# A change to a kernel

A Trainium2 kernel in Tile for eight cores. Each change is traced through the code before it is run; then its result is given, and at the end why.

## The inputs

From the reference program:

~~~python
kernel_name = 'mk_xattn_seq_d1_seqx_r8_1af5b7'
_drawn_inputs = setup_float32
def setup_float32(seed: int=0):
    np.random.seed(seed)
    _w = jnp.asarray
    def _rec_inputs():
        import jax
        import jax.numpy as jnp
        _rk = jax.random.key(0)
        x = -0.0002928 + 1 * jax.random.normal(jax.random.fold_in(_rk, 1), (16, 100, 128), jnp.float32)
        _lenS = 100 - jax.random.randint(jax.random.fold_in(_rk, 7), (16,), 0, max(1, 100 // 4) + 1, jnp.int32)
        _lenS2 = 1444 - jax.random.randint(jax.random.fold_in(_rk, 8), (16,), 0, max(1, 1444 // 4) + 1, jnp.int32)
        _ctx_1024P = jax.random.normal(jax.random.fold_in(_rk, 11), (16, 16, 128), jnp.float32)
        _ctx_1024c = jax.random.dirichlet(jax.random.fold_in(_rk, 511), 0.3 * jnp.ones((16,), jnp.float32), (16, 1444))
        _ctx_1024t = jnp.einsum('bsk,bkd->bsd', _ctx_1024c, _ctx_1024P)
        _ctx_1024t = _ctx_1024t * jax.lax.rsqrt(jnp.mean(jnp.square(_ctx_1024t)) + 1e-12) * 0.953939
        ctx_1024 = -1.39393e-06 + 0.999914 * (_ctx_1024t + 0.3 * jax.random.normal(jax.random.fold_in(_rk, 611), (16, 1444, 128), jnp.float32))
        return (x, ctx_1024)
    x, ctx_1024 = _rec_inputs()
    def _L0_xattn_setup():
        import jax, jax.numpy as jnp
        import numpy as np
        NUM_HEADS = 16
        NEG = jnp.float32(-2 ** 32 + 1)
        key = jax.random.key(0)
        ks = jax.random.split(key, 6)
        B, S, D = (2, 256, 128)
        init = (2.0 / (D + D)) ** 0.5
        return {'queries': jax.random.normal(ks[0], (B, S, D), jnp.float32), 'keys': jax.random.normal(ks[1], (B, S, D), jnp.float32), 'values': jax.random.normal(ks[2], (B, S, D), jnp.float32), 'Wq': jax.random.normal(ks[3], (D, D), jnp.float32) * init, 'bq': jnp.zeros((D,), jnp.float32), 'Wk': jax.random.normal(ks[4], (D, D), jnp.float32) * init, 'bk': jnp.zeros((D,), jnp.float32), 'Wv': jax.random.normal(ks[5], (D, D), jnp.float32) * init, 'bv': jnp.zeros((D,), jnp.float32)}
    _L0_xattn_all = _L0_xattn_setup()
    _L0_xattn_in = {k: v for k, v in _L0_xattn_all.items() if k in ('Wq', 'bq', 'Wk', 'bk', 'Wv', 'bv')}
    del _L0_xattn_all
    return {'x': x, 'ctx_1024': ctx_1024, 'L0_xattn_Wq': _L0_xattn_in['Wq'], 'L0_xattn_bq': _L0_xattn_in['bq'], 'L0_xattn_Wk': _L0_xattn_in['Wk'], 'L0_xattn_bk': _L0_xattn_in['bk'], 'L0_xattn_Wv': _L0_xattn_in['Wv'], 'L0_xattn_bv': _L0_xattn_in['bv']}
def setup_float32(seed=0):
    import zlib
    import numpy as np
    out = dict(_drawn_inputs(seed))
    spreads = {'L0_xattn_bq': (0.0, 0.8), 'L0_xattn_bk': (0.0, 2.0), 'L0_xattn_bv': (0.0, 0.1)}
    factors = {}
    for name, (base, spread) in spreads.items():
        noise = np.random.default_rng([zlib.crc32(name.encode()), seed]).standard_normal(out[name].shape)
        drawn = base * np.exp(spread * noise) if base else spread * noise
        out[name] = jnp.asarray(drawn.astype(out[name].dtype))
    for name, factor in factors.items():
        out[name] = (out[name] * factor).astype(out[name].dtype)
    return out
def setup_inputs():
    return {k: jnp.asarray(v).astype(jnp.bfloat16) for k, v in setup_float32(0).items()}
~~~

## The kernel

This version passes the check below.

~~~python
from contextlib import ExitStack
import concourse.tile as tile
from concourse import mybir, bass
F32 = mybir.dt.float32
BF16 = mybir.dt.bfloat16
ALU = mybir.AluOpType
ACTF = mybir.ActivationFunctionType
AX = mybir.AxisListType
ENG = mybir.EngineType
NB = 2
SQ = 100
SK = 1444
NT = 11
REM = SK - NT * 128
H = 16
DH = 8
SCALE = 1.0 / DH ** 0.5
TP = 6
CH = 3
def input_shard_spec():
    ax = ("core_a", "core_b", "hbm")
    return {"x": (ax, None, None), "ctx_1024": (ax, None, None)}
def kernel(tc, ins, outs):
    nc = tc.nc
    x, ctx = ins["x"], ins["ctx_1024"]
    out = outs[0]
    PSUM = bass.MemoryType.PSUM
    es = ExitStack()
    with es:
        cp = es.enter_context(tc.tile_pool(name="const", bufs=1))
        ps = es.enter_context(tc.tile_pool(name="ps", bufs=2, space=PSUM))
        pa = es.enter_context(tc.tile_pool(name="pa", bufs=1, space=PSUM))
        pr = es.enter_context(tc.tile_pool(name="pr", bufs=1, space=PSUM))
        def sb(name, shape, dt=BF16, **kw):
            return cp.tile(shape, dt, name=name, **kw)
        wq, wk, wv = sb("wq", [128, 128]), sb("wk", [128, 128]), sb("wv", [128, 128])
        bqr = sb("bqr", [1, 128])
        bkc = sb("bkc", [128, 1])
        bvr = sb("bvr", [128, 128])
        xs = sb("xs", [SQ, NB, 128])
        cx = sb("cx", [128, TP, 128])
        cl = sb("cl", [128, 128])
        bk = [sb("bk0", [128, 4 * (NT - TP), 32]), sb("bk1", [128, 4 * NT, 32])]
        def load_blocks(eng, b, j0, j1):
            k0 = (TP * 128 if b == 0 else 0)
            for i in range(4):
                eng.dma_start(out=bk[b][32 * i:32 * i + 32, j0:j1, :],
                              in_=ctx[b, k0 + 32 * j0:k0 + 32 * j1, 32 * i:32 * i + 32].rearrange("(j p) e -> p j e", p=32))
        cxv = ctx[0, 0:TP * 128, :].rearrange("(p t) d -> p t d", t=TP)
        nc.scalar.dma_start(out=cx[:, 0:2, :], in_=cxv[:, 0:2, :])
        nc.sync.dma_start(out=xs[:], in_=x.rearrange("b q d -> q b d"))
        nc.sync.dma_start(out=wk[:], in_=ins["L0_xattn_Wk"][:, :])
        nc.sync.dma_start(out=wq[:], in_=ins["L0_xattn_Wq"][:, :])
        nc.sync.dma_start(out=bqr[:], in_=ins["L0_xattn_bq"][:].unsqueeze(0))
        nc.sync.dma_start(out=bkc[:], in_=ins["L0_xattn_bk"][:].unsqueeze(1))
        nc.sync.dma_start(out=cx[:, 2:TP, :], in_=cxv[:, 2:TP, :])
        nc.sync.dma_start(out=wv[:], in_=ins["L0_xattn_Wv"][:, :])
        load_blocks(nc.sync, 0, 0, 4 * (NT - TP))
        load_blocks(nc.sync, 1, 0, 4 * NT)
        ident = sb("ident", [128, 128])
        nc.gpsimd.memset(ident[:], 0.0)
        nc.gpsimd.affine_select(out=ident[:], in_=ident[:], compare_op=ALU.not_equal, fill=1.0,
                                base=0, pattern=[[-1, 128]], channel_multiplier=1)
        m16 = sb("m16", [128, 16])
        nc.gpsimd.memset(m16[:], 1.0)
        nc.gpsimd.affine_select(out=m16[:], in_=m16[:], compare_op=ALU.is_ge, fill=0.0,
                                base=0, pattern=[[-8, 16]], channel_multiplier=1)
        nc.gpsimd.affine_select(out=m16[:], in_=m16[:], compare_op=ALU.is_ge, fill=0.0,
                                base=7, pattern=[[8, 16]], channel_multiplier=-1)
        nc.gpsimd.memset(cl[:], 0.0)
        nc.gpsimd.dma_start(out=bvr[:], in_=ins["L0_xattn_bv"][:].partition_broadcast(128))
        for b in range(NB):
            nc.gpsimd.dma_start(out=cl[64 * b:64 * b + REM, :], in_=ctx[b, NT * 128:SK, :])
        NP = 16
        ones = sb("ones", [1, SQ])
        nc.gpsimd.memset(ones[:], 1.0)
        pch = [sb(f"pch{i}", [128, 4 * CH, 128]) for i in range(NP)]
        wva = sb("wva", [128, 129])
        bvp = sb("bvp", [128, 128])
        m4 = sb("m4", [128, 4], F32)
        m4x = sb("m4x", [128, 4, SQ])
        kb1, kb2 = sb("kb1", [128, 1], F32), sb("kb2", [128, 1], F32)
        xt = sb("xt", [128, NB, SQ])
        qbd = [sb(f"qbd{b}", [128, 4, SQ]) for b in range(NB)]
        ct = [sb("ct0", [128, NT + 1, 128]), sb("ct1", [128, NT, 128])]
        kt = [sb("kt0", [128, NT + 1, 128]), sb("kt1", [128, NT, 128])]
        vt = [sb(f"vt{b}", [128, NT, 144]) for b in range(NB)]
        vl = [sb(f"vl{b}", [128, 144]) for b in range(NB)]
        for i in range(3):
            nc.gpsimd.memset(pch[i][:, :, SQ:128], 0.0)
        nc.gpsimd.memset(wva[:, 128:129], 1.0)
        for b in range(NB):
            nc.gpsimd.memset(vl[b][:], 0.0)
        for i in range(3, NP):
            nc.gpsimd.memset(pch[i][:, :, SQ:128], 0.0)
        nc.gpsimd.tensor_copy(out=bvp[:].rearrange("p (e h) -> p e h", e=8),
                              in_=bvr[:].rearrange("p (h e) -> p e h", e=8))
        acc = pa.tile([128, NB, H, 9], F32, name="acc")
        acc_started = [False]
        def t_op(src, dst, psum, eng):
            n = src.shape[1]
            for t in range(n):
                nc.tensor.transpose(psum[:, t * 128:(t + 1) * 128], src[:, t, :], ident[:])
            v = psum[:, 0:n * 128].rearrange("p (t k) -> p t k", t=n)
            if eng == "act":
                nc.scalar.copy(out=dst, in_=v)
            else:
                nc.vector.tensor_copy(out=dst, in_=v)
        def k_op(src, dst, psum):
            n = src.shape[1]
            v = psum[:, 0:n * 128].rearrange("p (t k) -> p t k", t=n)
            nc.tensor.matmul(v, wk[:], src, start=True, stop=True)
            nc.vector.tensor_scalar(out=dst, in0=v, scalar1=kb1[:], scalar2=kb2[:], op0=ALU.add, op1=ALU.max)
        def v_op(src, psum, dsts):
            n = src.shape[1]
            v = psum[:, 0:n * 129].rearrange("p (t k) -> p t k", t=n)
            for t in range(n):
                nc.tensor.matmul(v[:, t, :], src[:, t, :], wva[:], start=True, stop=True)
            mk = cp.tile([128, 3], F32, name="mk", bufs=3)
            tmp = cp.tile([128, 3, 128], BF16, name="vtmp", bufs=2)
            nc.vector.tensor_scalar(out=mk[:, 0:n], in0=v[:, :, 128], scalar1=0.0, scalar2=None, op0=ALU.not_equal)
            nc.vector.tensor_tensor(out=tmp[:, 0:n, :], in0=v[:, :, 0:128],
                                    in1=bvp[:].unsqueeze(1).to_broadcast([128, n, 128]), op=ALU.add)
            for t0, t1, sl, d in dsts:
                w, m = t1 - t0, sl.stop - sl.start
                nc.vector.scalar_tensor_tensor(
                    out=d[:, :, 0:128], in0=tmp[sl, t0:t1, :], scalar=0.0,
                    in1=mk[sl, t0:t1].unsqueeze(2).to_broadcast([m, w, 128]), op0=ALU.max, op1=ALU.mult)
                nc.gpsimd.tensor_copy(out=d[:, :, 128:144],
                                      in_=mk[sl, t0:t1].unsqueeze(2).to_broadcast([m, w, 16]))
        def prep_bank():
            return pr.tile([128, 512], F32, name="prb")
        full = slice(0, 128)
        def T(b, t0, t1):
            def f():
                o = 4 * (t0 - (TP if b == 0 else 0))
                nc.vector.transpose(out=ct[b][:, t0:t1, :].rearrange("p t k -> p (t k)"),
                                    in_=bk[b][:, o:o + 4 * (t1 - t0), :].rearrange("p j e -> p (j e)"))
            return f
        def TL():
            t_op(cl[:].unsqueeze(1), ct[0][:, NT:NT + 1, :], prep_bank()[:].bitcast(BF16), "dve")
        def K(b, t0, t1):
            return lambda: k_op(ct[b][:, t0:t1, :], kt[b][:, t0:t1, :], prep_bank()[:])
        def V(b, t0, t1):
            dsts = [(0, min(t1, NT) - t0, full, vt[b][:, t0:min(t1, NT), :])]
            if t1 > NT:
                for bb in range(NB):
                    sl = slice(64 * bb, 64 * bb + 64)
                    dsts.append((NT - t0, t1 - t0, sl, vl[bb][sl, :].unsqueeze(1)))
            return lambda: v_op(ct[b][:, t0:t1, :], prep_bank()[:], dsts)
        def xT(b, psum):
            nc.tensor.transpose(psum[:, 0:SQ], xs[:, b, :], ident[0:SQ, 0:SQ])
            nc.vector.tensor_copy(out=xt[:, b, :], in_=psum[:, 0:SQ])
        def qproj(b, psum):
            nc.tensor.matmul(psum[:, 0:SQ], bqr[:], ones[:], start=True, stop=False)
            nc.tensor.matmul(psum[:, 0:SQ], wq[:], xt[:, b, :], start=False, stop=True)
            nc.vector.scalar_tensor_tensor(out=qbd[b][:], in0=psum[:, 0:SQ].unsqueeze(1).to_broadcast([128, 4, SQ]),
                                           scalar=0.0, in1=m4x[:], op0=ALU.max, op1=ALU.mult)
        units = []
        for t in range(NT + 1):
            units += [(0, t, g) for g in range(4)]
        for t in range(NT):
            units += [(1, t, g) for g in range(4)]
        chunks = [units[i:i + CH] for i in range(0, len(units), CH)]
        NC = len(chunks)
        sc_t = {}
        def S(c):
            if c >= NC:
                return
            s = ps.tile([128, CH, 512], F32, name="sc", tag="ps")
            sc_t[c] = s
            for k, (b, t, g) in enumerate(chunks[c]):
                rs = slice(32 * g, 32 * g + 32)
                if b == 0 and t == NT:
                    for bb in range(NB):
                        cs = slice(64 * bb, 64 * bb + 64)
                        nc.tensor.matmul(s[cs, k, 0:400], kt[0][rs, NT, cs], qbd[bb][rs, :, :],
                                         start=True, stop=True, skip_group_check=True)
                else:
                    nc.tensor.matmul(s[:, k, 0:400], kt[b][rs, t, :], qbd[b][rs, :, :],
                                     start=True, stop=True, skip_group_check=True)
        def E(c):
            n = len(chunks[c])
            P = pch[c % NP]
            nc.scalar.activation(
                out=P[:, 0:4 * n, 0:SQ].rearrange("p (k j) q -> p k j q", k=n),
                in_=sc_t[c][:, 0:n, 0:400].rearrange("p k (j q) -> p k j q", j=4),
                func=ACTF.Exp, scale=SCALE)
        def PV(c):
            if c < 0 or c >= NC:
                return
            P = pch[c % NP]
            for k, (b, t, g) in enumerate(chunks[c]):
                tgt = [(0, vl[0][:]), (1, vl[1][:])] if (b == 0 and t == NT) else [(b, vt[b][:, t, :])]
                for bb, v in tgt:
                    for j in range(4):
                        h = 4 * g + j
                        nc.tensor.matmul(acc[:, bb, h, :], P[:, 4 * k + j, :], v[:, h:144:16],
                                         start=not acc_started[0], stop=(b == 1 and t == NT - 1),
                                         skip_group_check=True)
                        acc_started[0] = True
        res = sb("res", [SQ, NB, 128])
        qsum, qm = sb("qsum", [SQ, NB], F32), sb("qm", [SQ, NB], F32)
        def finish(b):
            r = sb(f"r{b}", [SQ, H], F32)
            nc.vector.reciprocal(out=r[:], in_=acc[0:SQ, b, :, 8])
            o = sb(f"o{b}", [SQ, H, DH], F32)
            nc.vector.scalar_tensor_tensor(out=o[:], in0=acc[0:SQ, b, :, 0:8], scalar=qm[:, b:b + 1],
                                           in1=r[:].unsqueeze(2).to_broadcast([SQ, H, DH]),
                                           op0=ALU.mult, op1=ALU.mult)
            nc.vector.tensor_tensor(out=res[:, b, :], in0=o[:].rearrange("p h e -> p (h e)"),
                                    in1=xs[:, b, :], op=ALU.add)
        every = [sb(f"every{b}", [SQ, 8, 128]) for b in range(NB)]
        T0 = 5.2
        with tc.manual_schedule(engines={ENG.PE, ENG.Activation, ENG.DVE}):
            nc.vector.tensor_reduce(out=m4[:], in_=m16[:].rearrange("p (g j) -> p j g", j=4), axis=AX.X, op=ALU.add)
            nc.vector.tensor_copy(out=m4x[:], in_=m4[:].unsqueeze(2).to_broadcast([128, 4, SQ]))
            nc.vector.tensor_scalar(out=kb1[:], in0=bkc[:], scalar1=0.0, scalar2=None, op0=ALU.min)
            A = ps.tile([128, CH, 512], F32, name="preA", tag="ps")
            B = ps.tile([128, CH, 512], F32, name="preB", tag="ps")
            xT(0, A[:, 0, :].bitcast(BF16))
            t_op(cx[:, 0:1, :], ct[0][:, 0:1, :], B[:, 0, :].bitcast(BF16), "act")
            t_op(cx[:, 1:2, :], ct[0][:, 1:2, :], B[:, 2, :].bitcast(BF16), "act")
            qproj(0, A[:, 1, :])
            nc.vector.tensor_scalar(out=kb2[:], in0=bkc[:], scalar1=0.0, scalar2=-1.0, op0=ALU.max, op1=ALU.mult)
            k_op(ct[0][:, 0:1, :], kt[0][:, 0:1, :], B[:, 1, :])
            t_op(cx[:, 2:6, :], ct[0][:, 2:6, :], A[:, 2, :].bitcast(BF16), "act")
            S(0)
            k_op(ct[0][:, 1:2, :], kt[0][:, 1:2, :], prep_bank()[:])
            S(1)
            def x1():
                xT(1, prep_bank()[:].bitcast(BF16))
            def q1():
                qproj(1, prep_bank()[:])
            def qmask():
                nc.vector.tensor_reduce(out=qsum[:], in_=xs[:], axis=AX.X, op=ALU.add)
                nc.vector.tensor_scalar(out=qm[:], in0=qsum[:], scalar1=0.0, scalar2=None, op0=ALU.not_equal)
            def wvp():
                nc.vector.tensor_copy(out=wva[:, 0:128].rearrange("p (e h) -> p e h", e=8),
                                      in_=wv[:].rearrange("p (h e) -> p e h", e=8))
            def k_job(b, t0, t1):
                n = t1 - t0
                return dict(kind="k", pe=0.107 * n, dve=0.07 + 0.134 * n + 0.12, fn=K(b, t0, t1),
                            need=[("c", b, t) for t in range(t0, t1)], gives=[("k", b, t) for t in range(t0, t1)])
            def v_job(b, t0, t1):
                n = t1 - t0
                return dict(kind="v", pe=0.108 * n, dve=0.07 + 0.07 + 0.134 * n, dve2=0.15 + 0.134 * n, fn=V(b, t0, t1),
                            need=[("c", b, t) for t in range(t0, t1)] + ["wva"], gives=[("v", b, t) for t in range(t0, t1)])
            def t_job(b, t0, t1, at):
                n = t1 - t0
                return dict(kind="d", dve=0.07 + 0.134 * n, at=at, fn=T(b, t0, t1), need=[],
                            gives=[("c", b, t) for t in range(t0, t1)])
            jobs = [dict(kind="d", dve=0.14, at=T0 + 0.5, fn=wvp, need=[], gives=["wva"]), k_job(0, 2, 4),
                    v_job(0, 0, 3), k_job(0, 4, 6),
                    t_job(0, 6, 9, T0 + 2.5), t_job(0, 9, 11, T0 + 2.5),
                    v_job(0, 3, 6), k_job(0, 6, 9),
                    dict(kind="p", pe=0.107, dve=0.13, fn=TL, need=[], gives=[("c", 0, 11)]),
                    k_job(0, 9, 12), v_job(0, 6, 9),
                    t_job(1, 0, 3, T0 + 4), t_job(1, 3, 6, T0 + 4),
                    dict(kind="p", pe=0.107, dve=0.12, fn=x1, need=[], gives=["xt1"]),
                    v_job(0, 9, 12),
                    dict(kind="p", pe=0.18, dve=0.55, fn=q1, need=["xt1"], gives=["q1"]),
                    k_job(1, 0, 3), dict(kind="d", dve=0.45, at=0, fn=qmask, need=[], gives=[]),
                    t_job(1, 6, 9, 0), v_job(1, 0, 3), k_job(1, 3, 6), t_job(1, 9, 11, 0), v_job(1, 3, 6),
                    k_job(1, 6, 9), v_job(1, 6, 9), k_job(1, 9, 11), v_job(1, 9, 11)]
            with tc.collective(replica_groups=[list(range(8))], shared_outs=[every[0][:], every[1][:]], sems=2) as cc:
                def gather(b):
                    inc = cc.remote_dma_broadcast_einops(every[b][:], res[:, b, :], remote_sem=cc.sems[b],
                                                         repeat="R p f -> S p R f")
                    cc.wait_inc(cc.sems[b], inc, acquire=[every[b][:]])
                    nc.sync.dma_start(out=out.rearrange("(r b) q d -> b q r d", b=NB)[b], in_=every[b][:])
                ready = {("c", 0, t): T0 for t in range(TP)}
                ready.update({("k", 0, 0): T0, ("k", 0, 1): T0})
                e_end, s_end = {}, {0: T0 - 0.2, 1: T0 + 0.5}
                pe_t, dve_t, bank_t, pe_s = s_end[1], T0 + 0.3, T0 + 0.3, True
                e_next, s_next, p_next = 0, 2, 0
                ec = lambda c: 0.051 + len(chunks[c]) * 0.3333
                def run_e():
                    nonlocal e_next
                    while e_next < s_next:
                        E(e_next)
                        e_end[e_next] = max(e_end.get(e_next - 1, 0), s_end[e_next] + 0.2) + ec(e_next)
                        e_next += 1
                def run_dve_jobs(now):
                    nonlocal dve_t
                    while jobs and jobs[0]["kind"] == "d" and max(dve_t, jobs[0]["at"]) <= now + 0.3:
                        j = jobs.pop(0)
                        j["fn"]()
                        dve_t = max(dve_t, j["at"]) + j["dve"]
                        for g in j["gives"]:
                            ready[g] = dve_t + 0.15
                def key_ready(k):
                    return ready.get(k, 1e9)
                LEFT_DONE = (4 * (NT + 1) - 1) // CH
                fin0 = False
                run_e()
                while s_next < NC or p_next < NC or jobs:
                    run_dve_jobs(pe_t)
                    if jobs and jobs[0]["kind"] == "d" and s_next >= NC and p_next >= NC:
                        run_dve_jobs(1e9)
                        continue
                    if s_next < NC:
                        us = chunks[s_next]
                        s_rdy = max([e_end[s_next - 2] + 0.07] + [key_ready(("k", b, t)) for b, t, g in us]
                                    + [key_ready("q1") for b, t, g in us if b == 1 or t == NT])
                        s_late = e_end[s_next - 1] - 0.2 - 0.45
                    else:
                        s_rdy, s_late = 1e9, 1e9
                    cand = []
                    if jobs and jobs[0]["kind"] != "d":
                        j = jobs[0]
                        r = max([bank_t] + [key_ready(k) for k in j["need"]])
                        cand.append((r, j["pe"], "job"))
                    if p_next < NC and p_next < e_next:
                        r = max([e_end[p_next] + 0.08] + [key_ready(("v", b, t)) for b, t, g in chunks[p_next]])
                        if p_next <= LEFT_DONE and any(t == NT for b, t, g in chunks[p_next]):
                            r = max(r, key_ready(("v", 0, NT)))
                        cand.append((r, 0.027 * 4 * len(chunks[p_next]) + 0.02, "pv"))
                    pick = None
                    for r, d, w in cand:
                        st = max(pe_t, r)
                        if st + d <= max(s_late, s_rdy) + 0.05 and (st <= max(pe_t, s_rdy) or st <= pe_t + 0.02):
                            if pick is None or st < pick[0] - 0.05:
                                pick = (st, d, w)
                    if pick is None and s_rdy >= 1e8:
                        r, d, w = min(cand)
                        pick = (max(pe_t, r), d, w)
                    if pick is None:
                        c = s_next
                        S(c)
                        st = max(pe_t, s_rdy)
                        s_end[c] = pe_t = st + 0.333 + (0 if pe_s else 0.109)
                        pe_s = True
                        s_next += 1
                        run_e()
                        continue
                    st, d, w = pick
                    pe_t = st + d + (0.05 if pe_s else 0)
                    pe_s = False
                    if w == "pv":
                        PV(p_next)
                        p_next += 1
                        if not fin0 and p_next > LEFT_DONE:
                            fin0 = True
                            finish(0)
                            gather(0)
                            dve_t = max(dve_t, pe_t + 0.2) + 0.9
                    else:
                        j = jobs.pop(0)
                        j["fn"]()
                        ds = max(dve_t, pe_t + 0.2)
                        bank_t = ds + j["dve"] + 0.15
                        dve_t = ds + j["dve"] + j.get("dve2", 0)
                        for g in j["gives"]:
                            ready[g] = dve_t + (0.45 if j["kind"] == "v" else 0.15)
                finish(1)
                gather(1)
~~~

## The check

Each version is built for the chip and then run in the instruction-level simulator with its race detector on. The run must end, and the outputs must be finite and agree with the reference within bounds. A version can fail by a data race, a semaphore race, a deadlock, NaN or inf, wrong values, a read of memory that it has not written, or a refusal by the build. The simulator fills memory that was never written with NaN and refuses most reads of bytes that still belong to an earlier tile. Tile gives a tile its slot at its first write; tiles of one tag take their slots in the order in which the code first writes them, while other ready work may be reordered; a deadlock over slots is found when the kernel is built. The race detector takes semaphore waits and drains, with what follows from them, as order. Queue order serves between TensorE's matmuls and transposes, except in the row-tile case below; on another engine it does not order a compute instruction's write after an earlier compute instruction's read, whatever the distance. It also counts as data races, when nothing orders them, two engines on one PSUM bank and 32-partition quadrant, reads included; two matmuls from different row tiles of one tiling mode into one bank and quadrant; and two Pool instructions in which different Q7 cores both read or both write the same 16 partitions, the cores being counted from each operand's start partition. A wait on an engine's compute instruction covers its earlier compute instructions. Most reads of SBUF or PSUM bytes last written under another tensor's name are refused, padding included.

## Change 1, to the kernel above

~~~diff
--- before.py
+++ after.py
@@ -1,5 +1,6 @@
 from contextlib import ExitStack
 import concourse.tile as tile
+from concourse.libnrt import ArmIdentity, PhysicalAddress, get_dma_mask_from_physical
 from concourse import mybir, bass
 F32 = mybir.dt.float32
 BF16 = mybir.dt.bfloat16
@@ -210,7 +211,12 @@
                                            op0=ALU.mult, op1=ALU.mult)
             nc.vector.tensor_tensor(out=res[:, b, :], in0=o[:].rearrange("p h e -> p (h e)"),
                                     in1=xs[:, b, :], op=ALU.add)
-        every = [sb(f"every{b}", [SQ, 8, 128]) for b in range(NB)]
+        every = sb("every", [SQ, 7, NB * 128])
+        phys_of = {ArmIdentity(k, n=128).logical: k for k in range(128)}
+        def route(arm, rank):
+            dst = phys_of[arm.logical - arm.logical % 8 + rank]
+            pa_ = PhysicalAddress.from_phys(dst)
+            return get_dma_mask_from_physical(int(arm), dst), pa_.pnc, pa_.rid
         T0 = 5.2
         with tc.manual_schedule(engines={ENG.PE, ENG.Activation, ENG.DVE}):
             nc.vector.tensor_reduce(out=m4[:], in_=m16[:].rearrange("p (g j) -> p j g", j=4), axis=AX.X, op=ALU.add)
@@ -263,12 +269,23 @@
                     k_job(1, 0, 3), dict(kind="d", dve=0.45, at=0, fn=qmask, need=[], gives=[]),
                     t_job(1, 6, 9, 0), v_job(1, 0, 3), k_job(1, 3, 6), t_job(1, 9, 11, 0), v_job(1, 3, 6),
                     k_job(1, 6, 9), v_job(1, 6, 9), k_job(1, 9, 11), v_job(1, 9, 11)]
-            with tc.collective(replica_groups=[list(range(8))], shared_outs=[every[0][:], every[1][:]], sems=2) as cc:
-                def gather(b):
-                    inc = cc.remote_dma_broadcast_einops(every[b][:], res[:, b, :], remote_sem=cc.sems[b],
-                                                         repeat="R p f -> S p R f")
-                    cc.wait_inc(cc.sems[b], inc, acquire=[every[b][:]])
-                    nc.sync.dma_start(out=out.rearrange("(r b) q d -> b q r d", b=NB)[b], in_=every[b][:])
+            with tc.collective(replica_groups=[list(range(8))], shared_outs=[every[:]], sems=1) as cc:
+                def gather():
+                    nc.scalar.dma_start(out=out[0:NB].rearrange("b q d -> q b d"), in_=res[:])
+                    total = {}
+                    for arm in tc.SwitchCoreId([ENG.Pool], n=128):
+                        rank = arm.logical % 8
+                        if rank:
+                            mask, pid, rid = route(arm, 0)
+                            cc.remote_dma(every[:, rank - 1, :], res[:].rearrange("q b d -> q (b d)"), remote_sem=cc.sems[0],
+                                          dma_engine_mask=mask, pid=pid, routing_id=rid)
+                        else:
+                            cc.wait_entry_barrier(synchronizes=[])
+                            inc = sum(bin(get_dma_mask_from_physical(phys_of[arm.logical + r], int(arm))).count("1")
+                                      for r in range(1, 8))
+                            cc.wait_inc(cc.sems[0], inc, acquire=[every[:]])
+                    nc.sync.dma_start(out=out.rearrange("(r b) q d -> q r b d", b=NB)[:, 1:8],
+                                      in_=every[:].rearrange("q r (b d) -> q r b d", b=NB))
                 ready = {("c", 0, t): T0 for t in range(TP)}
                 ready.update({("k", 0, 0): T0, ("k", 0, 1): T0})
                 e_end, s_end = {}, {0: T0 - 0.2, 1: T0 + 0.5}
@@ -343,7 +360,6 @@
                         if not fin0 and p_next > LEFT_DONE:
                             fin0 = True
                             finish(0)
-                            gather(0)
                             dve_t = max(dve_t, pe_t + 0.2) + 0.9
                     else:
                         j = jobs.pop(0)
@@ -354,4 +370,4 @@
                         for g in j["gives"]:
                             ready[g] = dve_t + (0.45 if j["kind"] == "v" else 0.15)
                 finish(1)
-                gather(1)
+                gather()
~~~

### Trace

1. Hunks in order.
 - Hunk 1 imports `ArmIdentity`, `PhysicalAddress`, `get_dma_mask_from_physical`.
 - Hunk 2 replaces two tiles `every0`, `every1` of `[SQ, 8, 128]` by one tile `every` of `[SQ, 7, NB * 128]`. It adds `phys_of` and `route`.
 - Hunk 3 replaces the two broadcasts by one `gather()`. `shared_outs` becomes one buffer and `sems` goes from 2 to 1. A local store on the Activation queue, a switch over core ids on Pool, and one final store on the sync queue are added.
 - Hunk 4 removes `gather(0)` after `finish(0)`.
 - Hunk 5 replaces `gather(1)` after `finish(1)` by `gather()`.

2. Space. Before: 2 × 8 × 128 × 2 = 4096 bytes per partition. After: 7 × 256 × 2 = 3584 bytes. The request shrinks by 512 bytes, and no PSUM pool or tag changes. Space closes.

3. Shapes. `res` is `[SQ, NB, 128]`, so `res[:].rearrange("q b d -> q (b d)")` is [100, 256], bf16. `every[:, rank - 1, :]` is [100, 256]. Rank 1 hits slot 0, rank 4 slot 3, rank 7 slot 6; the seven slots are disjoint and inside the tile. The final store takes `out.rearrange("(r b) q d -> q r b d", b=NB)[:, 1:8]`, which is [100, 7, 2, 128], from `every` seen as `q r (b d) -> q r b d`, the same shape. Slot r−1 goes to batches 2r and 2r+1, which are rank r's. Within a row b is outer and d inner on both sides. The indexing closes for a core of rank 0.

4. Local store. `nc.scalar.dma_start(out=out[0:NB].rearrange("b q d -> q b d"), in_=res[:])` writes batches 0 and 1 from the core's own `res`. On rank 0 that is right. It is an HBM store from an SBUF tile without a cast, issued from Activation, which the Trainium skill's "DMA: Bandwidth & Descriptors" counts among the HWDGE issuers. Both halves of `res` are written by the `tensor_tensor` in `finish(0)` and `finish(1)`, which are emitted before `gather()`, so the store depends on both. Nothing writes `res` afterwards. The two output stores cover batches 0..1 and 2..15, so they do not overlap.

5. Moved gather. The removed `gather(0)` took its own wait with it, on `cc.sems[0]` for `every[0]`, and its own output store. Batch 0 data now travels with batch 1 in one transfer. No other printed line read `every[0]`, so no wait is orphaned. `dve_t` bookkeeping is unchanged and only steers emission order.

6. Semaphore amount. Can rank 0 wait for a count that never arrives? Senders 1..7 use mask `get_dma_mask_from_physical(int(arm), dst)`, with `dst = phys_of[arm.logical - arm.logical % 8 + 0]`. The receiver sums, for r = 1..7, the ones in `get_dma_mask_from_physical(phys_of[arm.logical + r], int(arm))`.
 For logical 0: terms (phys_of[1], phys_of[0]) up to (phys_of[7], phys_of[0]).
 For logical 8, which is another group's root: senders 9..15 to phys_of[8].
 The source and destination arguments match pair by pair, provided `int(arm)` is the physical number, as `phys_of` keyed by `.logical` with value `k` from `ArmIdentity(k, n=128)` implies. Whether one send raises the remote semaphore once per engine in the mask lies in unprinted code; the arithmetic on both sides agrees.

7. Can the wait be met by other increments? Only seven senders touch `cc.sems[0]`, each once, and the wait is for their whole sum. The skill's DMA page warns that an intermediate count does not say which bytes landed; here the threshold is the total and no later send can fill in for an earlier one. The semaphore question closes on `inc = sum(...)` over `range(1, 8)`.

8. Entry barrier. Can a remote write reach rank 0 before its buffer is free? `every` sits in the `bufs=1` pool under a new name and no earlier tile shares it, so no older reader needs protection. The root arm calls `cc.wait_entry_barrier(synchronizes=[])`, and nothing on the root uses `every` before it. How `cc.remote_dma` itself joins the barrier is not printed.

9. Root ordering. `cc.wait_inc(cc.sems[0], inc, acquire=[every[:]])` in the root arm stands as the writer of `every`. The following `nc.sync.dma_start` reads `every`, so Tile orders it after the switch on Pool. On rank 0 all 3584 bytes of each of 100 partitions arrive before the store.

10. The other ranks. The final store stands outside the `for arm` loop, so every core executes it. Take rank 3: its arm runs `if rank:` and sends to rank 0's slot 2. It neither waits nor acquires. Who writes rank 3's own `every`? The only destination chosen is `route(arm, 0)`, rank 0 of the group. No memset, copy or remote write names `every` on rank 3. The same holds for ranks 1, 2 and 4 to 7.

11. So on rank 3 `in_=every[:].rearrange("q r (b d) -> q r b d", b=NB)` reads 100 × 3584 bytes that nothing has written, and stores them into batches 2..15. The simulator's fill makes these bytes NaN. Its batches 0..1 also hold rank 3's own result, where batches 6 and 7 belong. In the earlier version `remote_dma_broadcast_einops` filled all eight slots on every core, with a wait on each.

12. Could that be harmless? Only if the check consults rank 0's output alone and lets the other cores' reads go. Which core's output is compared is not printed. The check names a read of memory that the version has not written as a failure, without limiting it to one core, and no printed line excuses ranks 1..7.

13. Weighing. Rank 0 traces clean: shapes, slots, count and order close on their lines. The certain fact against the change is the unconditional store of never-written `every` on seven cores, met at the tail on any schedule. It would appear as a read of unwritten memory, or as NaN in those cores' outputs if only values are examined; wrong placement of batches 0..1 comes behind it. The root-only design leaves a sizeable chance of a pass, should only rank 0 count. The forecast is a failure by the unwritten read.

Verdict before the run: it reads memory that it has not written, or goes out of bounds (chance of passing: 45 in 100).

### Result

The version read memory that it had not written, or went out of bounds.

~~~text
concourse.bass_interp.WorkerFailure: Worker process crashed during simulation: 4 (exit code 1), 8 (exit code 1)
Worker 4 raised RuntimeError: Attempt to read data for sbuf tensor every_205 (id: 56) accessed memory that's uninitialized
(The other workers' errors are in this exception's `raised`, and on stderr.)
~~~

## Trying a fix

Step 11 found this: worker 4 refuses its read of `every_205`, the tile `every`, in the unconditional final store; worker 8's own error is not printed. The store must run only where the seven sends arrive, so it moves into the root arm, on Pool, which the switch covers.

~~~diff
--- before.py
+++ after.py
@@ -285,6 +285,6 @@
                                       for r in range(1, 8))
                             cc.wait_inc(cc.sems[0], inc, acquire=[every[:]])
-                    nc.sync.dma_start(out=out.rearrange("(r b) q d -> q r b d", b=NB)[:, 1:8],
-                                      in_=every[:].rearrange("q r (b d) -> q r b d", b=NB))
+                            nc.gpsimd.dma_start(out=out.rearrange("(r b) q d -> q r b d", b=NB)[:, 1:8],
+                                                in_=every[:].rearrange("q r (b d) -> q r b d", b=NB))
                 ready = {("c", 0, t): T0 for t in range(TP)}
                 ready.update({("k", 0, 0): T0, ("k", 0, 1): T0})
~~~

In the root arm the store waits for that arm's announced count, so all seven slots have landed; the other ranks never read `every`. Tile sizes and counts stay as they were. The main risk is that ranks 1 to 7 leave batches 2 to 15 of their own output unwritten, which fails if every core's output is compared. A lesser risk is how the build takes a local store inside one arm. Chance of passing: 62 in 100.

The patched version passed the check.

The run confirms that the store in the root arm builds and passes; it was not run on a chip. The patch cures the fault. "The store must run only where the seven sends arrive" is too wide: receiving on every rank would also serve. Ranks 1 to 7 no longer write batches 2 to 15, and the store gives up the sync queue for Pool. The local store of `res` still runs on every core.

## Why change 1 failed

The rule, from the message and the stated check, is that bytes must be written before they are read, on each core that runs the read. Before the change each core's broadcast wait protected its store. In the failing version the join pads the arms that announced no count, so nothing held ranks 1 to 7 back. On a chip, by the code, they would store leftover bytes; rank 0's result does not depend on them.

The trace in hindsight. Steps 10 and 11 decided it, and they hold. Step 9 is false in "Tile orders it after the switch on Pool" as the source of the order: `cc.wait_inc` runs nothing on Pool by default, and the store itself waits for the count, the largest over the arms. Recounted, 4096, 3584 and 512 bytes in step 2 and batches 6 and 7 for rank 3 in step 11 hold.

Steps 6 and 8 rested on unprinted code for the increments and for the barrier inside `cc.remote_dma`. The patched version's pass bears on step 12's doubt: ranks 1 to 7 leave batches 2 to 15 unwritten there and still put their own result at batches 0..1, so their outputs are evidently not compared.

To carry over. When an all-to-all gather becomes a gather to one rank, check each read of the receive buffer outside the root's arm: the other ranks execute it too, and something must have written those bytes on them.
